# A change to a kernel

A Trainium2 kernel in raw Bass. Each change is traced through the code before it is run; then its result is given, and at the end why.

## The inputs

From the reference program:

~~~python
kernel_name = 'mk_macaron_d1_jaxref_r8_b28879'
_drawn_inputs = setup_inputs
def setup_inputs(seed: int=0):
    np.random.seed(seed)
    _w = jnp.asarray
    def _L0_attn_setup():
        import jax, jax.numpy as jnp
        import numpy as np
        D_MODEL = 256
        D_HEAD = 128
        N_HEADS = 16
        D_LATENT = 64
        B = 2
        S = 256
        key = jax.random.key(seed)
        ks = jax.random.split(key, 6)
        sc = 0.02
        return {'x': jax.random.normal(ks[0], (B, S, D_MODEL), jnp.float32), 'W_down': jax.random.normal(ks[1], (D_LATENT, D_MODEL), jnp.float32) * sc, 'W_uk': jax.random.normal(ks[2], (N_HEADS * D_HEAD, D_LATENT), jnp.float32) * sc, 'W_uv': jax.random.normal(ks[3], (N_HEADS * D_HEAD, D_LATENT), jnp.float32) * sc, 'W_q': jax.random.normal(ks[4], (N_HEADS * D_HEAD, D_MODEL), jnp.float32) * sc, 'W_o': jax.random.normal(ks[5], (D_MODEL, N_HEADS * D_HEAD), jnp.float32) * sc}
    _L0_attn_in = _L0_attn_setup()
    def _L0_ffn_setup():
        import jax, jax.numpy as jnp
        import numpy as np
        import math
        NUM_EXPERTS = 12
        TOP_K = 2
        CAP_FACTOR = 1.25
        key = jax.random.key(seed)
        k0, k1, k2, k3, k4 = jax.random.split(key, 5)
        B, S, H, F = (4, 512, 256, 32)
        hidden_states = jax.random.normal(k0, (B, S, H), jnp.float32)
        gate_w = jax.random.normal(k1, (NUM_EXPERTS, H), jnp.float32) * 0.02
        w1 = jax.random.normal(k2, (NUM_EXPERTS, F, H), jnp.float32) * 0.02
        w2 = jax.random.normal(k3, (NUM_EXPERTS, H, F), jnp.float32) * 0.02
        w3 = jax.random.normal(k4, (NUM_EXPERTS, F, H), jnp.float32) * 0.02
        return dict(hidden_states=hidden_states, gate_w=gate_w, w1=w1, w2=w2, w3=w3)
    _L0_ffn_in = _L0_ffn_setup()
    _d = {'L0_attn_x': _L0_attn_in['x'], 'L0_attn_W_down': _L0_attn_in['W_down'], 'L0_attn_W_uk': _L0_attn_in['W_uk'], 'L0_attn_W_uv': _L0_attn_in['W_uv'], 'L0_attn_W_q': _L0_attn_in['W_q'], 'L0_attn_W_o': _L0_attn_in['W_o'], 'L0_ffn_gate_w': _L0_ffn_in['gate_w'], 'L0_ffn_w1': _L0_ffn_in['w1'], 'L0_ffn_w2': _L0_ffn_in['w2'], 'L0_ffn_w3': _L0_ffn_in['w3']}
    _x0 = _d['L0_attn_x']
    _d['L0_attn_x'] = jax.random.normal(jax.random.fold_in(jax.random.key(seed), 1), (2, 512, 256), dtype=_x0.dtype)
    del _x0
    return _d
def setup_inputs(seed=0):
    import zlib
    import numpy as np
    out = dict(_drawn_inputs(seed))
    spreads = {}
    factors = {'L0_attn_W_down': 7.206,
     'L0_attn_W_uk': 8.0,
     'L0_attn_W_uv': 6.324,
     'L0_attn_W_q': 8.0,
     'L0_attn_W_o': 6.436,
     'L0_ffn_gate_w': 8.0,
     'L0_ffn_w1': 8.0,
     'L0_ffn_w2': 8.0,
     'L0_ffn_w3': 8.0}
    for name, (base, spread) in spreads.items():
        noise = np.random.default_rng([zlib.crc32(name.encode()), seed]).standard_normal(out[name].shape)
        drawn = base * np.exp(spread * noise) if base else spread * noise
        out[name] = jnp.asarray(drawn.astype(out[name].dtype))
    for name, factor in factors.items():
        out[name] = (out[name] * factor).astype(out[name].dtype)
    return out
~~~

## The kernel

This version passes the check below. Parts that the changes do not touch are left out, as marked.

~~~python
import concourse.bass as bass
from concourse import mybir
from contextlib import ExitStack
def bass_macaron_moe_mla_moe(
    nc: bass.Bass,
    x_in: bass.AP,
    W_down: bass.AP,
    W_uk: bass.AP,
    W_uv: bass.AP,
    W_q: bass.AP,
    W_o: bass.AP,
    gate_w: bass.AP,
    w1: bass.AP,
    w2: bass.AP,
    w3: bass.AP,
    out: bass.AP,
):
    F32 = mybir.dt.float32
    BF16 = mybir.dt.bfloat16
    FP16 = mybir.dt.float16
    I32 = mybir.dt.int32
    ALU = mybir.AluOpType
    ACT = mybir.ActivationFunctionType
    AX = mybir.AxisListType
    P = 128
    B, SEQ, D = x_in.shape
    T = B * SEQ
    NB = T // P
    SB = SEQ // P
    DC = D // P
    HALF = T // 2
    HB = HALF // P
    E, F, _ = w1.shape
    EF = E * F
    FC = EF // P
    EPC = P // F
    CAP = -(-T * 5 // (E * 4))
    LAT = W_down.shape[0]
    H = W_uk.shape[0] // P
    NP = H // 2
    SCALE = 1.0 / float(P) ** 0.5
    EPS = 1e-5
    HUGE = 1.5e38
    HEAD_UNITS = [[(0, 2, 0), (0, 0, 3 * P)], [(0, 3, 0)], [(0, 1, 0), (1, 1, 2 * P)],
                  [(1, 2, 0), (1, 0, 3 * P)], [(1, 3, 0)]]
    HU = len(HEAD_UNITS)
    UNITS = 2 * HU
    LAST_UNIT = [2, 4]
    SCORE_BANK = [0, 1, 7, 2, 0, 1, 2, 0, 1, 7]
    HELD_BY = [-3, -2, -1, -4, 0, 1, 3, 4, 5, None]
    CTX_T_BANK = [(0, 7), (1, 2)]
    OUT_BANK = [3, 4]
# ... lines 53 to 55 left out
    with ctx:
        def sb(name, shape, dt):
            return ctx.enter_context(nc.sbuf_tensor(name, shape, dt))
        def sem(name):
            return ctx.enter_context(nc.semaphore(name))
        ident = sb("ident", [P, P], F32)
        identb = sb("identb", [P, P], BF16)
        tri = sb("tri", [P, P], BF16)
        onesb = sb("onesb", [P, P], BF16)
        maskneg = sb("maskneg", [P, P], BF16)
        rank_i = sb("rank_i", [P, NB, E], I32)
        rank = sb("rank", [P, NB, E], F32)
        sel = sb("sel", [2 * E, FC, P], BF16)
        X = sb("X", [P, NB, D], F32)
        xn = sb("xn", [P, NB, D], F32)
        xT = sb("xT", [P, DC, HALF], F32)
        xT_hi = sb("xT_hi", [P, DC, T], FP16)
        xT_lo = sb("xT_lo", [P, DC, T], FP16)
        st = sb("st", [P, NB, 6], F32)
        mv = sb("mv", [P, NB, 2], F32)
        ve = sb("ve", [P, NB], F32)
        std = sb("std", [P, NB], F32)
        rstd = sb("rstd", [P, NB], F32)
        ffn_buf = sb("ffn_buf", [P, 4, T], F32)
        g = ffn_buf[:, 0:FC, :]
        h1c = ffn_buf[:, FC, :].rearrange("p (b n) -> p b n", b=2)
        hT_hi = sb("hT_hi", [P, FC, T], BF16)
        hT_lo = sb("hT_lo", [P, FC, T], BF16)
        lg = sb("lg", [P, NB, E], F32)
        eq = sb("eq", [P, NB, E], F32)
        tb = sb("tb", [P, NB, E], F32)
        cp = sb("cp", [P, NB, E], F32)
        l2 = sb("l2", [P, NB, E], F32)
        top = sb("top", [P, 2, NB], F32)
        tr = sb("tr", [P, 2, NB], F32)
        dlt = sb("dlt", [P, NB], F32)
        e2 = sb("e2", [P, NB], F32)
        den = sb("den", [P, NB], F32)
        rec = sb("rec", [P, NB], F32)
        rw = sb("rw", [P, 2, NB], F32)
        chosen = sb("chosen", [P, 2, NB, E], BF16)
        kept = sb("kept", [P, 2, NB, E], F32)
        wgt = sb("wgt", [P, NB, E], F32)
        wgt_hl = sb("wgt_hl", [P, NB, 2, E], BF16)
        wgtT = sb("wgtT", [2 * E, T], BF16)
        w1n = sb("w1n", [P, FC, D], F32)
        w3n = sb("w3n", [P, FC, D], F32)
        w2n = sb("w2n", [P, DC, EF], F32)
        gaten = sb("gaten", [E, D], F32)
        wdn = sb("wdn", [LAT, D], F32)
        gateT = sb("gateT", [P, DC, E], F32)
        gate_rest = sb("gate_rest", [P, DC, E], F32)
        gate_parts = sb("gate_parts", [P, DC, 3, E], BF16)
        w1T = [sb("w1T_hi", [P, DC, EF], BF16), sb("w1T_lo", [P, DC, EF], BF16)]
        w3T = [sb("w3T_hi", [P, DC, EF], BF16), sb("w3T_lo", [P, DC, EF], BF16)]
        w2T = [sb("w2T_hi", [P, FC, D], BF16), sb("w2T_lo", [P, FC, D], BF16)]
        wdT = [sb("wdT_hi", [P, DC, 2, LAT], BF16), sb("wdT_lo", [P, DC, 2, LAT], BF16)]
        wuk = sb("wuk", [P, H, LAT], F32)
# ... lines 114 to 129 left out
        prob = sb("prob", [P, 2, SEQ], F32)
        pT_hi = sb("pT_hi", [P, 2, SEQ], FP16)
        pT_lo = sb("pT_lo", [P, 2, SEQ], FP16)
        nmax = sb("nmax", [P, UNITS, 2], F32)
        rsum = sb("rsum", [P, B, SB], F32)
        craw = sb("craw", [P, B, SB, LAT], F32)
        cst = sb("cst", [P, B, SB, LAT], F32)
        bank = [ctx.enter_context(nc.psum_tensor(f"bank{i}", [P, 512], F32)) for i in range(8)]
        ld = {n: sem(f"ld_{n}") for n in ("x0", "x1", "gate", "w1", "w3", "w2", "wd", "wq", "wuk", "wuv", "wo")}
        consts = sem("consts")
        ones_ready = sem("ones_ready")
        const_step = sem("const_step")
        var_ready = [sem(f"var_ready{i}") for i in range(3)]
        st_ready = sem("st_ready")
        std_ready = [sem(f"std_ready{i}") for i in range(3)]
        xn_ready = [sem(f"xn_ready{i}") for i in range(3)]
        xT_ps = [sem(f"xT_ps{i}") for i in range(3)]
        xT_32 = [sem(f"xT_32_{i}") for i in range(2)]
        xThi_ready = [sem(f"xThi_ready{i}") for i in range(3)]
        xTlo_ready = [sem(f"xTlo_ready{i}") for i in range(3)]
        lg_ps = [sem(f"lg_ps{i}") for i in range(2)]
        dlt_ready = [sem(f"dlt_ready{i}") for i in range(2)]
        e2_ready = [sem(f"e2_ready{i}") for i in range(2)]
        pos_ps = [sem(f"pos_ps{i}") for i in range(2)]
        wgt_ready = [sem(f"wgt_ready{i}") for i in range(2)]
        wgtT_ps = [sem(f"wgtT_ps{i}") for i in range(2)]
        wgtT_ready = [sem(f"wgtT_ready{i}") for i in range(2)]
        h_ps = [sem(f"h_ps{i}") for i in range(2)]
        h1_ready = [sem(f"h1_ready{i}") for i in range(2)]
        z_ready = [sem(f"z_ready{i}") for i in range(2)]
        silu_ready = [sem(f"silu_ready{i}") for i in range(2)]
        wexp_ps = [sem(f"wexp_ps{i}") for i in range(2)]
# ... lines 162 to 218 left out
        N_W = 2 * DC + 3
        GATE_AT = D + DC * LAT
        def tokens(t):
            return slice(t * HALF, (t + 1) * HALF)
        def blk(n):
            return slice(n * P, (n + 1) * P)
        def beyond(i, j):
            return isinstance(i, int) and i * UNITS + j >= NP * UNITS
        @block.sync
        def _(sp):
# ... lines 229 to 231 left out
            for c in range(DC):
                sp.dma_start(w2n[:, c, :].rearrange("p (e f) -> p e f", e=E),
                             w2[:, blk(c), :].rearrange("e p f -> p e f")).then_inc(ld["w2"], 16)
            sp.dma_start(wdn[:, :], W_down).then_inc(ld["wd"], 16)
            sp.dma_start(wq, W_q.rearrange("(h p) d -> p h d", p=P)).then_inc(ld["wq"], 16)
# ... lines 237 to 240 left out
            with sp.Fori(0, NP) as i:
                for t in range(2):
                    sp.wait_ge(u_lo, i * 2 + (t + 1))
                    for side in range(2):
                        for part in range(2):
                            sp.dma_start(uc[LAT * part:LAT * (part + 1), bass.ds(i * 2 + side, 1), tokens(t)],
                                         stage[LAT * side:LAT * (side + 1), 0, part:part + 1, tokens(t)]).then_inc(u_moved[t], 16)
            for n in range(NB):
                sp.wait_ge(x_added[2], n + 1)
                sp.dma_start(out_d[:, n, :], X[:, n, :]).then_inc(stored, 16)
            sp.wait_ge(stored, 16 * NB)
        @block.gpsimd
        def _(pool):
            nc.gpsimd.memset(onesb[:, :], 1.0).then_inc(ones_ready, 1)
            nc.gpsimd.memset(ident[:, :], 0.0)
            nc.gpsimd.memset(tri[:, :], 1.0)
            nc.gpsimd.memset(maskneg[:, :], 0.0)
            nc.gpsimd.memset(sel[:, :, :], 0.0)
            nc.gpsimd.memset(lat[:, :, LAT:LAT + 1], 1.0)
            nc.gpsimd.iota(rank_i[:, :, :], pattern=[[0, NB], [-1, E]], base=E, channel_multiplier=0).then_inc(const_step, 1)
            pool.wait_ge(const_step, 1)
            nc.gpsimd.affine_select(out=ident[:, :], in_=ident[:, :], compare_op=ALU.not_equal, fill=1.0,
                                    base=0, pattern=[[-1, P]], channel_multiplier=1)
            nc.gpsimd.affine_select(out=tri[:, :], in_=tri[:, :], compare_op=ALU.is_ge, fill=0.0,
                                    base=0, pattern=[[1, P]], channel_multiplier=-1)
            nc.gpsimd.affine_select(out=maskneg[:, :], in_=maskneg[:, :], compare_op=ALU.is_ge, fill=-1e30,
                                    base=0, pattern=[[-1, P]], channel_multiplier=1)
            nc.gpsimd.tensor_copy(rank[:, :, :], rank_i[:, :, :])
            nc.gpsimd.affine_select(out=sel[:, :, :], in_=sel[:, :, :], compare_op=ALU.not_equal, fill=1.0,
                                    base=0, pattern=[[EPC, FC], [1, EPC], [0, F]], channel_multiplier=-1).then_inc(const_step, 1)
            pool.wait_ge(const_step, 2)
            nc.gpsimd.tensor_copy(identb[:, :], ident[:, :])
            nc.gpsimd.affine_select(out=sel[:, :, :], in_=sel[:, :, :], compare_op=ALU.not_equal, fill=1.0,
                                    base=E, pattern=[[EPC, FC], [1, EPC], [0, F]], channel_multiplier=-1).then_inc(consts, 1)
            def ffn(L):
                for c in range(DC):
                    pool.wait_ge(xT_32[L], c + 1)
                    nc.gpsimd.tensor_tensor(xT_lo[:, c, tokens(0)], xT[:, c, :], xT_hi[:, c, tokens(0)],
                                            ALU.subtract).then_inc(xTlo_ready[2 * L], 1)
                if L == 0:
                    pool.wait_ge(w_lo, N_W + 1)
                    nc.gpsimd.tensor_copy(gate_parts[:, :, 0, :], gateT[:, :, :]).then_inc(gate_step, 1)
                    pool.wait_ge(gate_step, 1)
                    nc.gpsimd.tensor_tensor(gate_rest[:, :, :], gateT[:, :, :], gate_parts[:, :, 0, :], ALU.subtract).then_inc(gate_step, 1)
                    pool.wait_ge(gate_step, 2)
                    nc.gpsimd.tensor_copy(gate_parts[:, :, 1, :], gate_rest[:, :, :]).then_inc(gate_step, 1)
                    pool.wait_ge(gate_step, 3)
                    nc.gpsimd.tensor_tensor(gate_parts[:, :, 2, :], gate_rest[:, :, :], gate_parts[:, :, 1, :], ALU.subtract).then_inc(gate_step, 1)
                for s in (0, 1, 3):
                    t, j = divmod(s, FC)
                    pool.wait_ge(hThi_ready[L], s + 1)
                    nc.gpsimd.tensor_tensor(hT_lo[:, j, tokens(t)], g[:, j, tokens(t)], hT_hi[:, j, tokens(t)],
                                            ALU.subtract).then_inc(hTlo_pool[L], 1)
            ffn(0)
            pool.wait_ge(ld["wuv"], 16)
            nc.gpsimd.tensor_copy(wuv_hl[0][:, :, :], wuv[:, :, :]).then_inc(wuv_hi, 1)
            pool.wait_ge(wuv_hi, 1)
            nc.gpsimd.tensor_tensor(wuv_hl[1][:, :, :], wuv[:, :, :], wuv_hl[0][:, :, :], ALU.subtract).then_inc(wuv_lo, 1)
            pool.wait_ge(n_hi, 4)
            with pool.Fori(0, H - 1) as h:
                for b in range(B):
                    pool.wait_ge(rsum_ready, h * B + (b + 1))
                    pool.wait_ge(ctx_free, h * B + (B + b + 1))
                    nc.gpsimd.tensor_tensor(cst[:, b, :, :], craw[:, b, :, :],
                                            rsum[:, b, :].unsqueeze(2).to_broadcast([P, SB, LAT]), ALU.mult).then_inc(cst_ready, 1)
                    pool.wait_ge(cst_ready, h * B + (b + 1))
                    nc.gpsimd.tensor_copy(c_hi[:, SB * b:SB * (b + 1), bass.ts(h, LAT)], cst[:, b, :, :]).then_inc(chi_ready, 1)
                    pool.wait_ge(chi_ready, h * B + (b + 1))
                    nc.gpsimd.tensor_tensor(c_lo[:, SB * b:SB * (b + 1), bass.ts(h, LAT)], cst[:, b, :, :],
                                            c_hi[:, SB * b:SB * (b + 1), bass.ts(h, LAT)], ALU.subtract).then_inc(clo_ready, 1)
            ffn(1)
        @block.scalar
        def _(act):
# ... lines 314 to 316 left out
            def layernorm_std(i, t):
                act.wait_ge(var_ready[i], t + 1)
                half = slice(t * HB, (t + 1) * HB)
                nc.scalar.activation(std[:, half], ve[:, half], ACT.Sqrt).then_inc(std_ready[i], 1)
            def split_xT(L, t):
                for c in range(DC):
                    act.wait_ge(xT_ps[2 * L], DC * t + c + 1)
                    nc.scalar.copy(xT_hi[:, c, tokens(t)], bank[6 - 2 * t + c][:, :]).then_inc(xThi_ready[2 * L], 1)
                if t == 0:
                    for c in range(DC):
                        nc.scalar.copy(xT[:, c, :], bank[6 + c][:, :]).then_inc(xT_32[L], 1)
            def ffn(L):
                def copy_h1(s):
                    act.wait_ge(h_ps[L], s + 1)
                    if s >= 2:
                        act.wait_ge(z_ready[L], s - 1)
                    nc.scalar.copy(h1c[:, s % 2, :], bank[2 * (s % 2)][:, :]).then_inc(h1_ready[L], 1)
                def silu(s):
                    t, j = divmod(s, FC)
                    act.wait_ge(z_ready[L], s + 1)
                    nc.scalar.activation(g[:, j, tokens(t)], g[:, j, tokens(t)], ACT.Silu).then_inc(silu_ready[L], 1)
                def split_h(s):
                    t, j = divmod(s, FC)
                    act.wait_ge(hw_ready[L], s + 1)
                    nc.scalar.copy(hT_hi[:, j, tokens(t)], g[:, j, tokens(t)]).then_inc(hThi_ready[L], 1)
                copy_h1(0)
                split_xT(L, 1)
                copy_h1(1)
                silu(0)
                silu(1)
                act.wait_ge(dlt_ready[L], 1)
                nc.scalar.activation(e2[:, :], dlt[:, :], ACT.Exp).then_inc(e2_ready[L], 1)
                copy_h1(2)
                copy_h1(3)
                silu(2)
                silu(3)
                split_h(0)
                split_h(1)
                copy_h1(4)
                silu(4)
                split_h(2)
                copy_h1(5)
                silu(5)
                for s in range(3, 2 * FC):
                    split_h(s)
            layernorm_std(0, 0)
            for k, (src, dst) in enumerate(weight_splits()):
                act.wait_ge(w_ps, N_W if k >= N_W - 2 else k + 1)
                nc.scalar.copy(dst[0], src).then_inc(w_hi, 1)
                if k == 2 * DC - 1:
                    split_xT(0, 0)
# ... lines 368 to 381 left out
            def split_woT(k):
                act.wait_ge(woT_ps, k + 1)
                nc.scalar.copy(woT[0][:, 2 * k:2 * k + 2, :].rearrange("p h d -> p (h d)"), bank[4 + k % 3][:, :]).then_inc(woT_hi, 1)
            def split_N(k):
                act.wait_ge(n_ps, k + 1)
                nc.scalar.copy(Nv[0][:, 2 * k:2 * k + 2, :].rearrange("p h d -> p (h d)"), bank[3 + k][:, :]).then_inc(n_hi, 1)
            def split_queries(i, t):
                if not isinstance(i, int):
                    act.wait_ge(u_moved[t], i * 64)
                act.wait_ge(u_ps, i * 2 + (t + 1))
                nc.scalar.copy(stage[:, 0, 0, tokens(t)], bank[7][:, :]).then_inc(u_hi, 1)
# ... lines 393 to 400 left out
            def split(i, j):
                act.wait_ge(pT_ps, i * UNITS + (j + 1))
                nc.scalar.copy(pT_hi[:, j % 2, :], bank[3 + j % 2][:, :]).then_inc(pThi_ready, 1)
            def attention_step(i, j, queries=True):
                if not beyond(i, j + 3):
                    exponent(i, j + 3)
                if queries and j in (1, 3):
                    split_queries(i + 1, j // 2)
                if not beyond(i, j + 2):
                    split(i, j + 2)
# ... lines 411 to 434 left out
            def split_last_context(b):
                act.wait_ge(ctx_free, (H - 1) * B + B + b + 1)
                nc.scalar.copy(c_hi[:, SB * b:SB * (b + 1), (H - 1) * LAT:H * LAT], cst[:, b, :, :]).then_inc(chi_last, 1)
            def context_hi(r, waited):
                act.wait_ge(cT_ps, waited)
                nc.scalar.copy(stage[:, r, 0, :], bank[CTX_T_BANK[r][0]][:, :].bitcast(BF16)).then_inc(cThi_ready, 1)
# ... lines 441 to 453 left out
        def _(dve):
            steps = [0]
            def link(ins):
                steps[0] += 1
                ins.then_inc(dve_step, 1)
                dve.wait_ge(dve_step, steps[0])
            def variances(i, t):
                half = range(HB * t, HB * (t + 1))
                if i == 0:
                    dve.wait_ge(ld[f"x{t}"], 16 * (2 - t))
                for n in half:
                    nc.vector.bn_stats(st[:, n, :], X[:, n, :]).then_inc(st_ready, 1)
                aggregate(i, t)
            def statistics(k, n, waited):
                dve.wait_ge(x_added[k], waited)
                nc.vector.bn_stats(st[:, bass.ds(n, 1), :].rearrange("p a s -> p (a s)"),
                                   X[:, bass.ds(n, 1), :].rearrange("p a d -> p (a d)")).then_inc(st_ready, 1)
            def aggregate(i, t):
                half = range(HB * t, HB * (t + 1))
                dve.wait_ge(st_ready, NB * i + HB * (t + 1))
                for n in half:
                    last = nc.vector.bn_aggr(mv[:, n, :], st[:, n, :])
                link(last)
                nc.vector.tensor_scalar_add(ve[:, HB * t:HB * (t + 1)], mv[:, HB * t:HB * (t + 1), 1], EPS).then_inc(var_ready[i], 1)
            def normalise_tokens(i, t):
                dve.wait_ge(std_ready[i], t + 1)
                link(nc.vector.reciprocal(rstd[:, HB * t:HB * (t + 1)], std[:, HB * t:HB * (t + 1)]))
                for n in range(HB * t, HB * (t + 1)):
                    nc.vector.tensor_scalar(xn[:, n, :], X[:, n, :], mv[:, n, 0:1], rstd[:, n:n + 1],
                                            ALU.subtract, ALU.mult).then_inc(xn_ready[i], 1)
            def split_xT(L):
                for c in range(DC):
                    dve.wait_ge(xThi_ready[2 * L], DC + c + 1)
                    nc.vector.tensor_tensor(xT_lo[:, c, tokens(1)], bank[4 + c][:, :], xT_hi[:, c, tokens(1)],
                                            ALU.subtract).then_inc(xTlo_ready[2 * L], 1)
            def split_weights(ks):
                for k, (src, dst) in enumerate(weight_splits()):
                    if k in ks:
                        dve.wait_ge(w_hi, N_W if k >= N_W - 2 else k + 1)
                        nc.vector.tensor_tensor(dst[1], src, dst[0], ALU.subtract).then_inc(w_lo, 1)
            def over_experts(v):
                return v.unsqueeze(2).to_broadcast([P, NB, E])
            def choose(src, k):
                link(nc.vector.reduce_max(top[:, k, :], src, AX.X))
                link(nc.vector.tensor_tensor(eq[:, :, :], src, over_experts(top[:, k, :]), ALU.is_equal))
                link(nc.vector.tensor_tensor(tb[:, :, :], eq[:, :, :], rank[:, :, :], ALU.mult))
                link(nc.vector.reduce_max(tr[:, k, :], tb[:, :, :], AX.X))
                link(nc.vector.tensor_tensor(chosen[:, k, :, :], tb[:, :, :], over_experts(tr[:, k, :]), ALU.is_equal))
            def ffn(L):
                def product(s):
                    t, j = divmod(s, FC)
                    dve.wait_ge(h1_ready[L], s + 1)
                    nc.vector.tensor_tensor(g[:, j, tokens(t)], h1c[:, s % 2, :], bank[2 * (s % 2) + 1][:, :],
                                            ALU.mult).then_inc(z_ready[L], 1)
                def weigh(s):
                    t, j = divmod(s, FC)
                    dve.wait_ge(wexp_ps[L], s + 1)
                    dve.wait_ge(silu_ready[L], s + 1)
                    nc.vector.tensor_tensor(g[:, j, tokens(t)], g[:, j, tokens(t)], bank[5 + 2 * (s % 2)][:, :],
                                            ALU.mult).then_inc(hw_ready[L], 1)
                def split_h(s):
                    t, j = divmod(s, FC)
                    dve.wait_ge(hThi_ready[L], s + 1)
                    nc.vector.tensor_tensor(hT_lo[:, j, tokens(t)], g[:, j, tokens(t)], hT_hi[:, j, tokens(t)],
                                            ALU.subtract).then_inc(hTlo_dve[L], 1)
                product(0)
                product(1)
                dve.wait_ge(lg_ps[L], 1)
                link(nc.vector.tensor_reduce(lg[:, :, :], bank[6][:, 0:NB * 3 * E].rearrange("p (n r e) -> p n e r", n=NB, r=3),
                                             AX.X, ALU.add))
                choose(lg[:, :, :], 0)
                link(nc.vector.tensor_scalar(cp[:, :, :], chosen[:, 0, :, :], -0.5, -2.0 * HUGE, ALU.add, ALU.mult))
                link(nc.vector.tensor_tensor(l2[:, :, :], lg[:, :, :], cp[:, :, :], ALU.min))
                choose(l2[:, :, :], 1)
                nc.vector.tensor_tensor(dlt[:, :], top[:, 1, :], top[:, 0, :], ALU.subtract).then_inc(dlt_ready[L], 1)
                dve.wait_ge(dlt_ready[L], 1)
                dve.wait_ge(e2_ready[L], 1)
                link(nc.vector.tensor_scalar_add(den[:, :], e2[:, :], 1.0))
                link(nc.vector.reciprocal(rec[:, :], den[:, :]))
                nc.vector.tensor_scalar(rw[:, 0, :], rec[:, :], 0.5, None, ALU.mult)
                link(nc.vector.scalar_tensor_tensor(out=rw[:, 1, :], in0=rec[:, :], scalar=0.5, in1=e2[:, :],
                                                    op0=ALU.mult, op1=ALU.mult))
                dve.wait_ge(pos_ps[L], 1)
                link(nc.vector.scalar_tensor_tensor(
                    out=kept[:, :, :, :].rearrange("p s n e -> p (s n e)"), in0=bank[5][:, 0:2 * NB * E],
                    scalar=float(CAP), in1=chosen[:, :, :, :].rearrange("p s n e -> p (s n e)"),
                    op0=ALU.is_le, op1=ALU.mult))
                for k in range(2):
                    last = nc.vector.tensor_tensor(kept[:, k, :, :], kept[:, k, :, :], over_experts(rw[:, k, :]), ALU.mult)
                link(last)
                link(nc.vector.tensor_tensor(wgt[:, :, :], kept[:, 0, :, :], kept[:, 1, :, :], ALU.add))
                link(nc.vector.tensor_copy(wgt_hl[:, :, 0, :], wgt[:, :, :]))
                nc.vector.tensor_tensor(wgt_hl[:, :, 1, :], wgt[:, :, :], wgt_hl[:, :, 0, :],
                                        ALU.subtract).then_inc(wgt_ready[L], 1)
                product(2)
                dve.wait_ge(wgtT_ps[L], 1)
                nc.vector.tensor_copy(wgtT[:, :], bank[6][0:2 * E, :].bitcast(BF16)).then_inc(wgtT_ready[L], 1)
                product(3)
                weigh(0)
                weigh(1)
                product(4)
                weigh(2)
                weigh(3)
                split_h(2)
                product(5)
                weigh(4)
# ... lines 560 to 562 left out
                for n in range(NB):
                    dve.wait_ge(y_ps[L], n + 1)
                    nc.vector.tensor_tensor(X[:, n, :], X[:, n, :], bank[n % 4][:, 0:D], ALU.add).then_inc(x_added[2 * L], 1)
                    if L == 0:
                        if n > 0:
# ... lines 568 to 571 left out
                            normalise_tokens(1, 0)
            variances(0, 0)
            normalise_tokens(0, 0)
            split_weights(range(2 * DC))
            variances(0, 1)
            split_weights(range(2 * DC, N_W))
            nc.vector.tensor_copy(gateT[:, :, :], bank[5][:, GATE_AT:GATE_AT + DC * E].rearrange("p (c e) -> p c e", c=DC)).then_inc(w_lo, 1)
            normalise_tokens(0, 1)
            split_xT(0)
            dve.wait_ge(consts, 1)
            ffn(0)
            statistics(0, NB - 1, NB)
            aggregate(1, 1)
            normalise_tokens(1, 1)
            for k in range(4):
                dve.wait_ge(m_hi, k + 1)
                c, hg = divmod(k, 2)
                hi, lo = (m[:, c, 8 * hg:8 * hg + 8, :].rearrange("p h l -> p (h l)") for m in Mq)
                nc.vector.scalar_tensor_tensor(out=lo, in0=bank[4 + k][:, :], scalar=SCALE, in1=hi,
                                               op0=ALU.mult, op1=ALU.subtract).then_inc(m_lo, 1)
            for k in range(2 * DC):
                t, c = divmod(k, DC)
                dve.wait_ge(xThi_ready[1], k + 1)
                nc.vector.tensor_tensor(xT_lo[:, c, tokens(t)], bank[k][:, :], xT_hi[:, c, tokens(t)],
                                        ALU.subtract).then_inc(xTlo_ready[1], 1)
            def split_woT(k):
                dve.wait_ge(woT_hi, k + 1)
                hi, lo = (w[:, 2 * k:2 * k + 2, :].rearrange("p h d -> p (h d)") for w in woT)
                nc.vector.tensor_tensor(lo, bank[4 + k % 3][:, :], hi, ALU.subtract).then_inc(woT_lo, 1)
            def split_N(k):
                dve.wait_ge(n_hi, k + 1)
                hi, lo = (m[:, 2 * k:2 * k + 2, :].rearrange("p h d -> p (h d)") for m in Nv)
                nc.vector.tensor_tensor(lo, bank[3 + k][:, :], hi, ALU.subtract).then_inc(n_lo, 1)
            def split_queries(i, t):
                dve.wait_ge(u_hi, i * 2 + (t + 1))
                nc.vector.tensor_tensor(stage[:, 0, 1, tokens(t)], bank[7][:, :], stage[:, 0, 0, tokens(t)],
                                        ALU.subtract).then_inc(u_lo, 1)
            def row_max(i, j):
                u = j % UNITS
# ... lines 611 to 620 left out
            def split(i, j):
                dve.wait_ge(pThi_ready, i * UNITS + (j + 1))
                nc.vector.tensor_tensor(pT_lo[:, j % 2, :], bank[3 + j % 2][:, :], pT_hi[:, j % 2, :],
                                        ALU.subtract).then_inc(pTlo_ready, 1)
            def take_context(i, side, b):
                src = bank[5 + b][:, 0:SB * (LAT + 1)].rearrange("p (q l) -> p q l", q=SB)
                dve.wait_ge(clo_ready, i * (2 * B) + (side * B + 1 + b))
                dve.wait_ge(ctx_ps, i * (2 * B) + (side * B + b + 1))
                nc.vector.reciprocal(rsum[:, b, :], src[:, :, LAT]).then_inc(rsum_ready, 1)
                nc.vector.tensor_copy(craw[:, b, :, :], src[:, :, 0:LAT]).then_inc(ctx_free, 1)
            def normalise_last(b):
                src = bank[5 + b][:, 0:SB * (LAT + 1)].rearrange("p (q l) -> p q l", q=SB)
                dve.wait_ge(clo_ready, (H - 1) * B + 1 + b)
                dve.wait_ge(ctx_ps, (H - 1) * B + b + 1)
                nc.vector.reciprocal(rsum[:, b, :], src[:, :, LAT]).then_inc(rsum_ready, 1)
                dve.wait_ge(rsum_ready, (H - 1) * B + b + 1)
                nc.vector.tensor_tensor(cst[:, b, :, :], src[:, :, 0:LAT],
                                        rsum[:, b, :].unsqueeze(2).to_broadcast([P, SB, LAT]), ALU.mult).then_inc(ctx_free, 1)
            def attention_step(i, j, queries=True):
                side, unit = divmod(j - 1, HU)
                if j and unit in LAST_UNIT:
# ... lines 642 to 653 left out
            for t in range(2):
                dve.wait_ge(lat_hi, t + 1)
                nc.vector.tensor_tensor(latT_lo[:, tokens(t)], bank[t][:, :], latT_hi[:, tokens(t)],
                                        ALU.subtract).then_inc(lat_lo, 1)
            split_queries(0, 1)
            dve.wait_ge(lat_hi, 3)
            nc.vector.tensor_tensor(lat[:, :, LAT + 1:2 * LAT + 1], bank[2][:, :].rearrange("p (n l) -> p n l", n=NB),
                                    lat[:, :, 0:LAT], ALU.subtract).then_inc(lat_lo, 1)
            nc.vector.memset(rsum[:, :, :], 0.0).then_inc(ctx_free, B)
            nc.vector.memset(cst[:, :, :, :], 0.0).then_inc(clo_ready, B)
# ... lines 664 to 674 left out
            def split_last_context(b):
                dve.wait_ge(chi_last, b + 1)
                nc.vector.tensor_tensor(c_lo[:, SB * b:SB * (b + 1), (H - 1) * LAT:H * LAT], cst[:, b, :, :],
                                        c_hi[:, SB * b:SB * (b + 1), (H - 1) * LAT:H * LAT], ALU.subtract).then_inc(clo_last, b + 1)
            def context_lo(r, waited):
                dve.wait_ge(cThi_ready, waited)
                nc.vector.tensor_copy(stage[:, r, 1, :], bank[CTX_T_BANK[r][1]][:, :].bitcast(BF16)).then_inc(cTlo_ready, 1)
            def add_attention(r, n, waited):
                dve.wait_ge(attn_ps, waited)
                nc.vector.tensor_tensor(X[:, bass.ds(n, 1), :], X[:, bass.ds(n, 1), :],
                                        bank[OUT_BANK[r]][:, 0:D].unsqueeze(1), ALU.add).then_inc(x_added[1], 1)
            normalise_last(0)
            split(NP - 1, UNITS - 1)
# ... lines 688 to 691 left out
            def two_blocks(i):
                context_lo(1, i * 2 + 2)
                add_attention(0, i * 2, i * 2 + 1)
                context_lo(0, i * 2 + 3)
                statistics(1, i * 2, i * 2 + 1)
                add_attention(1, i * 2 + 1, i * 2 + 2)
                statistics(1, i * 2 + 1, i * 2 + 2)
# ... lines 699 to 714 left out
        def _(pe):
            mm = nc.tensor.matmul
            def split_product(dst, left, right, K, start=True, stop=True):
                terms = [(0, 0, k) for k in range(K)] + [(0, 1, k) for k in range(K)] + [(1, 0, k) for k in range(K)]
                for n, (a, b, k) in enumerate(terms):
                    last = mm(dst, left(k)[a], right(k)[b], start=start and n == 0, stop=stop and n == len(terms) - 1)
                return last
            def transpose_xn(i, t, banks):
                pe.wait_ge(xn_ready[i], HB * (t + 1))
                for c in range(DC):
                    for n in range(HB):
                        last = nc.tensor.transpose(bank[banks + c][:, blk(n)], xn[:, HB * t + n, blk(c)], ident[:, :])
                    last.then_inc(xT_ps[i], 1)
            def ffn(L):
                HIDDEN = [(0, n, w, k) for n in range(2) for w in range(2) for k in range(DC)]
                HI = len(HIDDEN)
                HIDDEN += [(1, n, 0, k) for n in range(2) for k in range(DC)]
                def hidden(s, first=0, until=len(HIDDEN)):
                    t, j = divmod(s, FC)
                    for m in range(first, until):
                        part, n, w, k = HIDDEN[m]
                        if m == 0:
                            pe.wait_ge(xThi_ready[2 * L], DC * (t + 1))
                            if s >= 2:
                                pe.wait_ge(z_ready[L], s - 1)
                        if m == HI:
                            pe.wait_ge(xTlo_ready[2 * L], DC * (t + 1))
                        last = mm(bank[2 * (s % 2) + n][:, :], (w1T, w3T)[n][w][:, k, blk(j)],
                                  (xT_hi, xT_lo)[part][:, k, tokens(t)],
                                  start=(part == 0 and w == 0 and k == 0), stop=(part == 1 and k == DC - 1))
                    if until == len(HIDDEN):
                        last.then_inc(h_ps[L], 1)
                def spread(s):
                    t, j = divmod(s, FC)
                    if s >= 2:
                        pe.wait_ge(hw_ready[L], s - 1)
                    mm(bank[5 + 2 * (s % 2)][:, :], sel[:, j, :], wgtT[:, tokens(t)], start=True, stop=True).then_inc(wexp_ps[L], 1)
                def logits(n):
                    if n % HB == 0:
                        pe.wait_ge(xTlo_ready[2 * L], DC * (n // HB + 1))
                    if n == 0:
                        pe.wait_ge(xT_32[L], DC)
                        pe.wait_ge(gate_step, 4)
                    dst = bank[6][:, n * 3 * E:(n + 1) * 3 * E]
                    parts = [gate_parts[:, c, :, :].rearrange("p r e -> p (r e)") for c in range(DC)]
                    mm(dst, xT_hi[:, 0, blk(n)], parts[0], start=True, stop=False)
                    for c in range(DC):
                        mm(dst[:, 0:2 * E], xT_lo[:, c, blk(n)], parts[c][:, 0:2 * E], start=False, stop=False)
                    for c in range(1, DC):
                        last = mm(dst, xT_hi[:, c, blk(n)], parts[c], start=False, stop=(c == DC - 1))
                    if n == NB - 1:
                        last.then_inc(lg_ps[L], 1)
                def second_half():
                    if L == 0:
                        pe.wait_ge(w_lo, N_W + 1)
                    else:
                        pe.wait_ge(x_added[1], NB)
                    transpose_xn(2 * L, 1, 4)
                def positions():
                    pe.wait_ge(dlt_ready[L], 1)
                    picks = chosen[:, :, :, :].rearrange("p s n e -> p (s n e)")
                    G = 2 * NB
                    mm(bank[5][:, 0:G * E], tri[:, :], picks, start=True, stop=False)
                    for k in range(1, G):
                        last = mm(bank[5][:, k * E:G * E], onesb[:, :], picks[:, 0:(G - k) * E], start=False, stop=(k == G - 1))
                    last.then_inc(pos_ps[L], 1)
                def transpose_weights():
                    pe.wait_ge(wgt_ready[L], 1)
                    for n in range(NB):
                        last = nc.tensor.transpose(bank[6][0:2 * E, :].bitcast(BF16)[:, blk(n)],
                                                   wgt_hl[:, n, :, :].rearrange("p a e -> p (a e)"), identb[:, :])
                    last.then_inc(wgtT_ps[L], 1)
                if L == 0:
                    pe.wait_ge(w_lo, 2 * DC)
                hidden(0)
                hidden(1, 0, 6)
                second_half()
                hidden(1, 6)
                for n in range(NB):
                    logits(n)
                hidden(2)
                hidden(3, 0, 6)
                positions()
                hidden(3, 6)
                transpose_weights()
                hidden(4, 0, 6)
                pe.wait_ge(wgtT_ready[L], 1)
                spread(0)
                spread(1)
                hidden(4, 6)
                hidden(5, 0, 4)
# ... lines 806 to 809 left out
                for n in range(NB):
# ... lines 811 to 813 left out
                    if n == 2:
                        pe.wait_ge(z_ready[L], 2 * FC)
                    pe.wait_ge(hThi_ready[L], FC * (t + 1))
                    if n >= 4:
                        pe.wait_ge(x_added[2 * L], n - 3)
# ... lines 819 to 874 left out
            def queries(i, t):
                if not (isinstance(i, int) and t == 0):
                    pe.wait_ge(u_lo, i * 2 + t)
                split_product(bank[7][:, :],
                              lambda k: [m[:, k, bass.ds(i * 2, 2), :].rearrange("p h l -> p (h l)") for m in Mq],
                              lambda k: [xT_hi[:, k, tokens(t)], xT_lo[:, k, tokens(t)]], DC).then_inc(u_ps, 1)
# ... lines 881 to 901 left out
            def transposes(i, j):
                pe.wait_ge(prob_ready, i * UNITS + (j + 1))
                if not (isinstance(i, int) and i == 0 and j < 2):
                    pe.wait_ge(pTlo_ready, i * UNITS + (j - 1))
                for k in range(SB):
                    last = nc.tensor.transpose(bank[3 + j % 2][:, blk(k)], prob[:, j % 2, blk(k)], ident[:, :])
                last.then_inc(pT_ps, 1)
            def context(i, j):
# ... lines 910 to 921 left out
                if unit in LAST_UNIT:
                    last.then_inc(ctx_ps, 1)
            def attention_step(i, j, with_queries=True):
                if with_queries and j in (1, 3):
                    queries(i + 1, j // 2)
                if not beyond(i, j + 4):
                    scores(i, j + 4)
                context(i, j)
                if not beyond(i, j + 2):
                    transposes(i, j + 2)
# ... lines 932 to 971 left out
            def transpose_context(r, n):
                for part, src in enumerate((c_hi, c_lo)):
                    for k in range(NP):
                        last = nc.tensor.transpose(bank[CTX_T_BANK[r][part]][:, :].bitcast(BF16)[:, blk(k)], src[:, n, blk(k)], identb[:, :])
                last.then_inc(cT_ps, 1)
            def project(r, waited):
                pe.wait_ge(cTlo_ready, waited)
                split_product(bank[OUT_BANK[r]][:, 0:D],
                              lambda k: [stage[:, r, part, blk(k)] for part in range(2)],
                              lambda k: [m[:, k, :] for m in Nv], NP).then_inc(attn_ps, 1)
# ... lines 982 to 986 left out
            def two_blocks(i):
                transpose_context(1, i * 2 + 1)
                project(0, i * 2 + 1)
                transpose_context(0, i * 2 + 2)
                project(1, i * 2 + 2)
# ... lines 992 to 1002 left out
_INS = ['L0_attn_x', 'L0_attn_W_down', 'L0_attn_W_uk', 'L0_attn_W_uv', 'L0_attn_W_q', 'L0_attn_W_o',
        'L0_ffn_gate_w', 'L0_ffn_w1', 'L0_ffn_w2', 'L0_ffn_w3']
_OUTS = [((2, 512, 256), 'float32')]
def kernel(**inputs):
# ... lines 1007 to 1012 left out
    for name in _INS:
        a = _np.ascontiguousarray(inputs[name])
        arrays[f"in_{name}_dram"] = a
        args.append(nc.dram_tensor(f"in_{name}_dram", a.shape, _mybir.dt.from_np(a.dtype), kind="ExternalInput").ap())
    for i, (shape, dtype) in enumerate(_OUTS):
        dt = _mybir.dt.from_np(_np.dtype(dtype))
        args.append(nc.dram_tensor(f"out_{i}_dram", shape, dt, kind="ExternalOutput").ap())
# ... lines 1020 to 1024 left out
~~~

## The check

Each version is built for the chip and then run in the instruction-level simulator with its race detector on. The run must end, and the outputs must be finite and agree with the reference within bounds. A version can fail by a data race, a semaphore race, a deadlock, NaN or inf, wrong values, a read of memory that it has not written, or a refusal by the build. The simulator fills memory that was never written with NaN and refuses most reads of bytes that still belong to an earlier tile. The race detector takes semaphore waits and drains, with what follows from them, as order. Queue order serves between TensorE's matmuls and transposes, except in the row-tile case below; on another engine it does not order a compute instruction's write after an earlier compute instruction's read, whatever the distance. It also counts as data races, when nothing orders them, two engines on one PSUM bank and 32-partition quadrant, reads included; two matmuls from different row tiles of one tiling mode into one bank and quadrant; and two Pool instructions in which different Q7 cores both read or both write the same 16 partitions, the cores being counted from each operand's start partition. A wait on an engine's compute instruction covers its earlier compute instructions. Most reads of SBUF or PSUM bytes last written under another tensor's name are refused, padding included.

## Change 1, to the kernel above

~~~diff
--- before.py
+++ after.py
@@ -65,7 +65,7 @@
         maskneg = sb("maskneg", [P, P], BF16)
         rank_i = sb("rank_i", [P, NB, E], I32)
         rank = sb("rank", [P, NB, E], F32)
-        sel = sb("sel", [2 * E, FC, P], BF16)
+        sel = sb("sel", [P, FC, P], BF16)
         X = sb("X", [P, NB, D], F32)
         xn = sb("xn", [P, NB, D], F32)
         xT = sb("xT", [P, DC, HALF], F32)
@@ -84,20 +84,16 @@
         lg = sb("lg", [P, NB, E], F32)
         eq = sb("eq", [P, NB, E], F32)
         tb = sb("tb", [P, NB, E], F32)
-        cp = sb("cp", [P, NB, E], F32)
         l2 = sb("l2", [P, NB, E], F32)
         top = sb("top", [P, 2, NB], F32)
         tr = sb("tr", [P, 2, NB], F32)
         dlt = sb("dlt", [P, NB], F32)
-        e2 = sb("e2", [P, NB], F32)
-        den = sb("den", [P, NB], F32)
-        rec = sb("rec", [P, NB], F32)
+        share = sb("share", [P, 2, NB], F32)
         rw = sb("rw", [P, 2, NB], F32)
         chosen = sb("chosen", [P, 2, NB, E], BF16)
         kept = sb("kept", [P, 2, NB, E], F32)
-        wgt = sb("wgt", [P, NB, E], F32)
-        wgt_hl = sb("wgt_hl", [P, NB, 2, E], BF16)
-        wgtT = sb("wgtT", [2 * E, T], BF16)
+        wgt_hl = sb("wgt_hl", [P, NB, P], BF16)
+        wgtT = sb("wgtT", [P, T], BF16)
         w1n = sb("w1n", [P, FC, D], F32)
         w3n = sb("w3n", [P, FC, D], F32)
         w2n = sb("w2n", [P, DC, EF], F32)
@@ -136,7 +132,7 @@
         cst = sb("cst", [P, B, SB, LAT], F32)
         bank = [ctx.enter_context(nc.psum_tensor(f"bank{i}", [P, 512], F32)) for i in range(8)]
         ld = {n: sem(f"ld_{n}") for n in ("x0", "x1", "gate", "w1", "w3", "w2", "wd", "wq", "wuk", "wuv", "wo")}
-        consts = sem("consts")
+        sel_rows = sem("sel_rows")
         ones_ready = sem("ones_ready")
         const_step = sem("const_step")
         var_ready = [sem(f"var_ready{i}") for i in range(3)]
@@ -149,7 +145,8 @@
         xTlo_ready = [sem(f"xTlo_ready{i}") for i in range(3)]
         lg_ps = [sem(f"lg_ps{i}") for i in range(2)]
         dlt_ready = [sem(f"dlt_ready{i}") for i in range(2)]
-        e2_ready = [sem(f"e2_ready{i}") for i in range(2)]
+        share_ready = [sem(f"share_ready{i}") for i in range(2)]
+        chosen_ready = [sem(f"chosen_ready{i}") for i in range(2)]
         pos_ps = [sem(f"pos_ps{i}") for i in range(2)]
         wgt_ready = [sem(f"wgt_ready{i}") for i in range(2)]
         wgtT_ps = [sem(f"wgtT_ps{i}") for i in range(2)]
@@ -257,6 +254,7 @@
             nc.gpsimd.memset(maskneg[:, :], 0.0)
             nc.gpsimd.memset(sel[:, :, :], 0.0)
             nc.gpsimd.memset(lat[:, :, LAT:LAT + 1], 1.0)
+            nc.gpsimd.memset(wgt_hl[:, :, :], 0.0)
             nc.gpsimd.iota(rank_i[:, :, :], pattern=[[0, NB], [-1, E]], base=E, channel_multiplier=0).then_inc(const_step, 1)
             pool.wait_ge(const_step, 1)
             nc.gpsimd.affine_select(out=ident[:, :], in_=ident[:, :], compare_op=ALU.not_equal, fill=1.0,
@@ -270,8 +268,11 @@
                                     base=0, pattern=[[EPC, FC], [1, EPC], [0, F]], channel_multiplier=-1).then_inc(const_step, 1)
             pool.wait_ge(const_step, 2)
             nc.gpsimd.tensor_copy(identb[:, :], ident[:, :])
-            nc.gpsimd.affine_select(out=sel[:, :, :], in_=sel[:, :, :], compare_op=ALU.not_equal, fill=1.0,
-                                    base=E, pattern=[[EPC, FC], [1, EPC], [0, F]], channel_multiplier=-1).then_inc(consts, 1)
+            for row in range(1, 4):
+                if row > 1:
+                    pool.wait_ge(sel_rows, row - 1)
+                nc.gpsimd.affine_select(out=sel[:, :, :], in_=sel[:, :, :], compare_op=ALU.not_equal, fill=1.0, base=row * E,
+                                        pattern=[[EPC, FC], [1, EPC], [0, F]], channel_multiplier=-1).then_inc(sel_rows, 1)
             def ffn(L):
                 for c in range(DC):
                     pool.wait_ge(xT_32[L], c + 1)
@@ -345,7 +346,8 @@
                 silu(0)
                 silu(1)
                 act.wait_ge(dlt_ready[L], 1)
-                nc.scalar.activation(e2[:, :], dlt[:, :], ACT.Exp).then_inc(e2_ready[L], 1)
+                nc.scalar.activation(share[:, 0, :], dlt[:, :], ACT.Tanh, scale=-0.5)
+                nc.scalar.activation(share[:, 1, :], dlt[:, :], ACT.Tanh, scale=0.5).then_inc(share_ready[L], 1)
                 copy_h1(2)
                 copy_h1(3)
                 silu(2)
@@ -493,12 +495,14 @@
                         nc.vector.tensor_tensor(dst[1], src, dst[0], ALU.subtract).then_inc(w_lo, 1)
             def over_experts(v):
                 return v.unsqueeze(2).to_broadcast([P, NB, E])
-            def choose(src, k):
+            def choose(L, src, k):
                 link(nc.vector.reduce_max(top[:, k, :], src, AX.X))
                 link(nc.vector.tensor_tensor(eq[:, :, :], src, over_experts(top[:, k, :]), ALU.is_equal))
                 link(nc.vector.tensor_tensor(tb[:, :, :], eq[:, :, :], rank[:, :, :], ALU.mult))
                 link(nc.vector.reduce_max(tr[:, k, :], tb[:, :, :], AX.X))
-                link(nc.vector.tensor_tensor(chosen[:, k, :, :], tb[:, :, :], over_experts(tr[:, k, :]), ALU.is_equal))
+                nc.vector.tensor_tensor(chosen[:, k, :, :], tb[:, :, :], over_experts(tr[:, k, :]),
+                                        ALU.is_equal).then_inc(chosen_ready[L], 1)
+                dve.wait_ge(chosen_ready[L], k + 1)
             def ffn(L):
                 def product(s):
                     t, j = divmod(s, FC)
@@ -521,33 +525,29 @@
                 dve.wait_ge(lg_ps[L], 1)
                 link(nc.vector.tensor_reduce(lg[:, :, :], bank[6][:, 0:NB * 3 * E].rearrange("p (n r e) -> p n e r", n=NB, r=3),
                                              AX.X, ALU.add))
-                choose(lg[:, :, :], 0)
-                link(nc.vector.tensor_scalar(cp[:, :, :], chosen[:, 0, :, :], -0.5, -2.0 * HUGE, ALU.add, ALU.mult))
-                link(nc.vector.tensor_tensor(l2[:, :, :], lg[:, :, :], cp[:, :, :], ALU.min))
-                choose(l2[:, :, :], 1)
+                choose(L, lg[:, :, :], 0)
+                link(nc.vector.scalar_tensor_tensor(
+                    out=l2[:, :, :].rearrange("p n e -> p (n e)"), in0=chosen[:, 0, :, :].rearrange("p n e -> p (n e)"),
+                    scalar=-HUGE, in1=lg[:, :, :].rearrange("p n e -> p (n e)"), op0=ALU.mult, op1=ALU.add))
+                choose(L, l2[:, :, :], 1)
                 nc.vector.tensor_tensor(dlt[:, :], top[:, 1, :], top[:, 0, :], ALU.subtract).then_inc(dlt_ready[L], 1)
-                dve.wait_ge(dlt_ready[L], 1)
-                dve.wait_ge(e2_ready[L], 1)
-                link(nc.vector.tensor_scalar_add(den[:, :], e2[:, :], 1.0))
-                link(nc.vector.reciprocal(rec[:, :], den[:, :]))
-                nc.vector.tensor_scalar(rw[:, 0, :], rec[:, :], 0.5, None, ALU.mult)
-                link(nc.vector.scalar_tensor_tensor(out=rw[:, 1, :], in0=rec[:, :], scalar=0.5, in1=e2[:, :],
-                                                    op0=ALU.mult, op1=ALU.mult))
+                dve.wait_ge(share_ready[L], 1)
+                nc.vector.tensor_scalar(rw[:, :, :], share[:, :, :], 0.25, 0.25, ALU.mult, ALU.add)
                 dve.wait_ge(pos_ps[L], 1)
                 link(nc.vector.scalar_tensor_tensor(
                     out=kept[:, :, :, :].rearrange("p s n e -> p (s n e)"), in0=bank[5][:, 0:2 * NB * E],
                     scalar=float(CAP), in1=chosen[:, :, :, :].rearrange("p s n e -> p (s n e)"),
                     op0=ALU.is_le, op1=ALU.mult))
-                for k in range(2):
-                    last = nc.vector.tensor_tensor(kept[:, k, :, :], kept[:, k, :, :], over_experts(rw[:, k, :]), ALU.mult)
-                link(last)
-                link(nc.vector.tensor_tensor(wgt[:, :, :], kept[:, 0, :, :], kept[:, 1, :, :], ALU.add))
-                link(nc.vector.tensor_copy(wgt_hl[:, :, 0, :], wgt[:, :, :]))
-                nc.vector.tensor_tensor(wgt_hl[:, :, 1, :], wgt[:, :, :], wgt_hl[:, :, 0, :],
-                                        ALU.subtract).then_inc(wgt_ready[L], 1)
+                link(nc.vector.tensor_tensor(kept[:, :, :, :].rearrange("p s n e -> p (s n) e"),
+                                             kept[:, :, :, :].rearrange("p s n e -> p (s n) e"),
+                                             rw[:, :, :].rearrange("p s n -> p (s n)").unsqueeze(2).to_broadcast([P, 2 * NB, E]),
+                                             ALU.mult))
+                hi, lo = (wgt_hl[:, :, part * 2 * E:(part + 1) * 2 * E].rearrange("p n (s e) -> p s n e", s=2) for part in range(2))
+                link(nc.vector.tensor_copy(hi, kept[:, :, :, :]))
+                nc.vector.tensor_tensor(lo, kept[:, :, :, :], hi, ALU.subtract).then_inc(wgt_ready[L], 1)
                 product(2)
                 dve.wait_ge(wgtT_ps[L], 1)
-                nc.vector.tensor_copy(wgtT[:, :], bank[6][0:2 * E, :].bitcast(BF16)).then_inc(wgtT_ready[L], 1)
+                nc.vector.tensor_copy(wgtT[:, :], bank[6][:, :].bitcast(BF16)).then_inc(wgtT_ready[L], 1)
                 product(3)
                 weigh(0)
                 weigh(1)
@@ -578,7 +578,7 @@
             nc.vector.tensor_copy(gateT[:, :, :], bank[5][:, GATE_AT:GATE_AT + DC * E].rearrange("p (c e) -> p c e", c=DC)).then_inc(w_lo, 1)
             normalise_tokens(0, 1)
             split_xT(0)
-            dve.wait_ge(consts, 1)
+            dve.wait_ge(sel_rows, 3)
             ffn(0)
             statistics(0, NB - 1, NB)
             aggregate(1, 1)
@@ -770,19 +770,26 @@
                     else:
                         pe.wait_ge(x_added[1], NB)
                     transpose_xn(2 * L, 1, 4)
+                FIRST, SECOND = (slice(k * NB * E, (k + 1) * NB * E) for k in range(2))
+                def rank_within(k, start, stop):
+                    pe.wait_ge(chosen_ready[L], k + 1)
+                    dst = bank[5][:, (FIRST, SECOND)[k]]
+                    picks = chosen[:, k, :, :].rearrange("p n e -> p (n e)")
+                    mm(dst, tri[:, :], picks, start=start, stop=False)
+                    for n in range(1, NB):
+                        last = mm(dst[:, n * E:NB * E], onesb[:, :], picks[:, 0:(NB - n) * E], start=False, stop=stop and n == NB - 1)
+                    return last
+                def positions_of_first():
+                    rank_within(0, True, False)
+                    for n in range(NB):
+                        mm(bank[5][:, SECOND].rearrange("p (n e) -> p n e", n=NB), onesb[:, :],
+                           chosen[:, 0, n, :].unsqueeze(1).to_broadcast([P, NB, E]), start=False, stop=False)
                 def positions():
-                    pe.wait_ge(dlt_ready[L], 1)
-                    picks = chosen[:, :, :, :].rearrange("p s n e -> p (s n e)")
-                    G = 2 * NB
-                    mm(bank[5][:, 0:G * E], tri[:, :], picks, start=True, stop=False)
-                    for k in range(1, G):
-                        last = mm(bank[5][:, k * E:G * E], onesb[:, :], picks[:, 0:(G - k) * E], start=False, stop=(k == G - 1))
-                    last.then_inc(pos_ps[L], 1)
+                    rank_within(1, False, True).then_inc(pos_ps[L], 1)
                 def transpose_weights():
                     pe.wait_ge(wgt_ready[L], 1)
                     for n in range(NB):
-                        last = nc.tensor.transpose(bank[6][0:2 * E, :].bitcast(BF16)[:, blk(n)],
-                                                   wgt_hl[:, n, :, :].rearrange("p a e -> p (a e)"), identb[:, :])
+                        last = nc.tensor.transpose(bank[6][:, :].bitcast(BF16)[:, blk(n)], wgt_hl[:, n, :], identb[:, :])
                     last.then_inc(wgtT_ps[L], 1)
                 if L == 0:
                     pe.wait_ge(w_lo, 2 * DC)
@@ -793,6 +800,7 @@
                 for n in range(NB):
                     logits(n)
                 hidden(2)
+                positions_of_first()
                 hidden(3, 0, 6)
                 positions()
                 hidden(3, 6)
~~~

### Trace

1. The diff in order:
 - `sel` becomes [128, 3, 128].
 - `cp`, `e2`, `den`, `rec`, `wgt` go and `share` comes.
 - `wgt_hl` becomes [128, 8, 128] and `wgtT` [128, 1024].
 - Semaphore `consts` becomes `sel_rows`; `e2_ready` becomes `share_ready`; `chosen_ready` is new.
 - Pool zeroes `wgt_hl` and runs three further selects on `sel`.
 - ACT runs two Tanh instead of one Exp.
 - DVE `choose` signals `chosen_ready`; masking, weights and hi/lo split are rewritten; the `wgtT` copy takes all of bank 6.
 - PE splits the position count in bank 5 in two, with a broadcast moving operand, and transposes 128 columns of `wgt_hl` into bank 6.

2. Space. Per partition `sel` and `wgtT` cost what they did, since fewer partitions still reserve the bytes. `wgt_hl` grows from 384 to 2048 bytes; `cp` and `wgt` return 384 each, `e2`, `den`, `rec` 96, and `share` takes 64. Net is about +864 bytes. The full total cannot be formed, and growth is small.

3. Rows of `sel`. The select fills 1.0 where `row*E + 4c + i - p == 0`, so row 0 fills p = 4c+i (0..11), row 1 fills 12..23, row 2 24..35, row 3 36..47. Rows 48..127 stay 0 from the memset over all 128. Is each in-place select ordered behind the previous one? Base 0 signals `const_step` 2, which is waited; row 1 raises `sel_rows` to 1; row 2 waits 1, row 3 waits 2. Final value 3 meets `dve.wait_ge(sel_rows, 3)`. All Pool operands start at partition 0, so each core keeps its own partitions. The order closes.

4. Does anything lose the `consts` wait? `tri`, `onesb`, `identb`, `rank`, `sel` and the `wgt_hl` memset all precede `sel_rows` 3 on Pool, and a wait covers earlier instructions. DVE passes it before `ffn(0)`. In `ffn`, PE reads `tri` and `onesb` after `chosen_ready`, `identb` and `wgt_hl` after `wgt_ready`, `sel` after `wgtT_ready`, all DVE signals later than that wait. Whether an unprinted line names `consts` cannot be seen.

5. `choose`. For k=0 the last instruction raises `chosen_ready[L]` to 1 and DVE waits 1; for k=1, 2. Only DVE increments it, and there is one semaphore per layer, so no wait can be met by a foreign increment. The wait also covers the reads of `tb` and `tr`. `link` counts its own calls in `steps[0]`, so dropping a link shifts nothing in the printed uses.

6. Masking. `chosen * -HUGE + lg`: for a chosen expert, -1.5e38 + lg is finite; for another, -0 + lg is exactly lg. The second maximum and `is_equal` work as before. All three operands are flattened to [128, 96], in SBUF.

7. Shares. The old first weight is 0.5/(1+e^d), with d = `dlt`. The new one is 0.25 + 0.25·tanh(-d/2), which is equal; the second with +d/2 equals 0.5·e^d/(1+e^d). DVE reads `share` after `share_ready[L]` ≥ 1, put on the second Tanh and covering the first. DVE dropped its own `dlt_ready` wait; ACT waited on it before signalling, so the order follows. In layer 1 the write of `dlt` follows `share_ready[0]`, and ACT's write of `share` follows `dlt_ready[1]`, later than DVE's read.

8. `rw` is written by a `tensor_scalar` without `link`. Is the product's read of it ordered? The next DVE instruction, the `kept` one, is linked, and that wait covers the `rw` write before it. The product then reads [128, 16, 12] against a broadcast of the 16 values: s·8+n matches on both. It closes. In layer 1 the overwrite follows the linked product.

9. `hi` and `lo`. Column part·24 + s·12 + e of block n, agreeing with `sel` rows 0..47. `hi` copy is linked before the subtraction. The subtraction has three free dims 2, 8, 12; the Trainium skill (DVE scalar operands page) gives this form three 3-D patterns, and its SBUF page keeps the partition count outside those pairs, so three free dims fit. Columns 48..127 hold Pool's zeros. In layer 1 `hi` is rewritten after `wgtT_ps[0]`, which PE raised behind `wgt_ready[0]`, so PE's reads and DVE's earlier ones of `hi` and `kept` are done.

10. Transposes. Eight [128,128] bf16 blocks fill 1024 bf16, the 2 KiB of bank 6, and now all four quadrants. Other accesses: ACT's copy for `xT_32` was waited in `logits(0)`; DVE's reduction of bank 6 precedes `wgt_ready`; DVE's copy waits `wgtT_ps`. `wgtT` rows 48..127 are written as zeros and meet zeros in `sel`, so no NaN. Stationary and moving both have K = 128. The four product terms sum to hi+lo of both slots.

11. Bank 5, ordering. PE now enters after `hidden(2)` with `chosen_ready` ≥ 1, earlier than `dlt_ready`. Could DVE or ACT still read the xT transposes there? `logits(4)` waited `xTlo_ready[2L]` ≥ 4, which includes DVE's two subtractions of banks 4 and 5, behind ACT's copies in `xThi_ready`. So both are done. DVE next reads bank 5 after `pos_ps`, put on the last matmul of the bank; `spread(0)` follows `wgtT_ready`, after that read.

12. Bank 5, written bits. `rank_within(0, True, False)` starts with `tri` over columns 0..95. By the Trainium skill's PSUM page this clears bits over the whole bank in every quadrant written and sets 0..95. Then for n=0 the broadcast matmul covers 96..191 with bits clear: overwrite, bits set. n=1..7 add. `rank_within(1, False, True)` adds. `hidden(3, 0, 6)` in between has s%2 = 1, banks 2 and 3, so its starts clear nothing here. No stale transpose value survives.

13. Counts. First slot, block 0: tri only; block 3: tri·p3 + ones·(p2+p1+p0); block 7: seven earlier ones. Second slot, block b: ones over all eight first-slot blocks, plus its own prefix. The old loop, for group 8+b, summed all groups before it: the same. Output [128, 8, 12] matches the zero-step moving operand [128, 8, 12]; both have 96 columns, partitions in dim 0.

14. `chosen` slots: DVE writes slot 1 while PE reads slot 0, disjoint bytes. Layer 1's rewrite follows `pos_ps[0]`, which covers `positions_of_first`.

15. Deadlock? PE waits `chosen_ready` 1; DVE reaches it after `lg_ps`, which PE signals before `hidden(2)`. ACT needs `dlt_ready`, DVE needs only `lg_ps` for it. `positions` needs 2, which DVE gives without `pos_ps`. No cycle.

16. Weighing: no fault followed. The riskiest new access is the start=False broadcast matmul into columns 96..191 of bank 5, closed by `mm(dst, tri[:, :], picks, start=start, stop=False)` with start True, which clears the bank's bits. The remaining doubt lies in unprinted users of `consts` and in operand-form checks. A pass is forecast.

Verdict before the run: it passes the check (chance of passing: 88 in 100).

### Result

The version passed the check.

## Why change 1 passed

A near version failed with a data race:

~~~text
RaceCondition: Single-core race (core 0)
READ(sel) without proper synchronization with prior op WRITE(sel) which is Pool instruction #20, but this READ is only synchronized with Pool instructions through #18.
Prior Instruction I-175 :  PL TensorScalarAffineSelect out=[dt.bfloat16@sel_set:[[384, 128], [1, 384]]] in=[R[Pool_val_1065353216_176], dt.bfloat16@sel_set:[[384, 128], [1, 384]]] base=12 pattern=[[4, 3], [1, 4], [0, 32]] channel_multiplier=-1 compare_op=AluOpType.not_equal fill_value=nan 
[cut]
~~~

From that version to this one:

~~~diff
--- before.py
+++ after.py
@@ -133,5 +133,5 @@
         bank = [ctx.enter_context(nc.psum_tensor(f"bank{i}", [P, 512], F32)) for i in range(8)]
         ld = {n: sem(f"ld_{n}") for n in ("x0", "x1", "gate", "w1", "w3", "w2", "wd", "wq", "wuk", "wuv", "wo")}
-        consts = sem("consts")
+        sel_rows = sem("sel_rows")
         ones_ready = sem("ones_ready")
         const_step = sem("const_step")
@@ -270,7 +270,8 @@
             nc.gpsimd.tensor_copy(identb[:, :], ident[:, :])
             for row in range(1, 4):
-                last = nc.gpsimd.affine_select(out=sel[:, :, :], in_=sel[:, :, :], compare_op=ALU.not_equal, fill=1.0,
-                                               base=row * E, pattern=[[EPC, FC], [1, EPC], [0, F]], channel_multiplier=-1)
-            last.then_inc(consts, 1)
+                if row > 1:
+                    pool.wait_ge(sel_rows, row - 1)
+                nc.gpsimd.affine_select(out=sel[:, :, :], in_=sel[:, :, :], compare_op=ALU.not_equal, fill=1.0, base=row * E,
+                                        pattern=[[EPC, FC], [1, EPC], [0, F]], channel_multiplier=-1).then_inc(sel_rows, 1)
             def ffn(L):
                 for c in range(DC):
@@ -578,5 +579,5 @@
             normalise_tokens(0, 1)
             split_xT(0)
-            dve.wait_ge(consts, 1)
+            dve.wait_ge(sel_rows, 3)
             ffn(0)
             statistics(0, NB - 1, NB)
~~~

The easiest place to break was the in-place chain on `sel`. Each `affine_select` of the row loop reads all of `sel`, which the one before has just written. In this version row 1 follows `pool.wait_ge(const_step, 2)`. Rows 2 and 3 follow `pool.wait_ge(sel_rows, row - 1)`, and each select carries `.then_inc(sel_rows, 1)`. Every read is therefore behind a wait on the preceding write, and `dve.wait_ge(sel_rows, 3)` covers the last one.

The near version issued the three selects with no wait between them and only `last.then_inc(consts, 1)`. Its message names the unsynchronised write as Pool #20, with `base=12`. That is `row * E` for row 1, E being 12. The cut message does not name the reader, which is likely the row 2 select. That read was synchronised with Pool only through #18, so nothing covered #20.

The rule comes from the message and the check: Pool queue order is not taken as order for a read after a write, and a semaphore wait is. The passing kernel before the change had a single select after `const_step` 2, so no such pair followed it. The Trainium skill's GPSIMD page warns of reads of partitions that a different core wrote. Here every operand starts at partition 0, so each core rereads its own partitions, and the chip effect was not run.

The trace in hindsight. The forecast was right. Step 3 decided it: it asked whether each in-place select was ordered behind the previous one and closed that with `const_step` 2, which the near version also had, and the `sel_rows` waits, which it lacked.

One step has false words. Step 15: "DVE needs only `lg_ps` for it". Before `dlt`, DVE also runs `product(0)` and `product(1)`, which wait for `h1_ready[L]` at 1 and 2; no cycle follows from that.

Step 4 left unseen users of `consts` open; the pass settles that doubt, and step 16's doubt about operand forms, for the build and simulator only. Step 16 ranked the bank 5 broadcast matmul as riskiest, while the near version failed at `sel`.

To carry over. When one in-place Pool instruction becomes a loop over the same tensor, check that between trips there is a wait for the trip before or an explicit drain, and that the consumer is ordered behind the last trip, by its own wait or through another engine's signal.
